# A change to a kernel

A Trainium2 kernel in raw Bass. Each change is traced through the code before it is run; then its result is given, and at the end why.

## The inputs

From the reference program:

~~~python
kernel_name = 'mk_dlrm_tower_d1_rec_r8_466c62'
~~~

The reference program's inputs, by name, type and shape:

~~~text
dense_ctx: float32 [512, 16]
ids: int32 [512, 32]
tbl_0: float32 [125000, 64]
tbl_1: float32 [125000, 64]
tbl_2: float32 [125000, 64]
tbl_3: float32 [1000, 64]
tbl_4: float32 [12500, 64]
tbl_5: float32 [12500, 64]
tbl_6: float32 [1250, 64]
tbl_7: float32 [12500, 64]
tbl_8: float32 [1250, 64]
tbl_9: float32 [1000, 64]
tbl_10: float32 [1000, 64]
tbl_11: float32 [1000, 64]
tbl_12: float32 [12500, 64]
tbl_13: float32 [1250, 64]
tbl_14: float32 [1250, 64]
tbl_15: float32 [1250, 64]
tbl_16: float32 [1000, 64]
tbl_17: float32 [12500, 64]
tbl_18: float32 [12500, 64]
tbl_19: float32 [12500, 64]
tbl_20: float32 [1250, 64]
tbl_21: float32 [1250, 64]
tbl_22: float32 [1250, 64]
tbl_23: float32 [1250, 64]
tbl_24: float32 [1000, 64]
tbl_25: float32 [1250, 64]
tbl_26: float32 [1250, 64]
tbl_27: float32 [1000, 64]
tbl_28: float32 [1000, 64]
tbl_29: float32 [1250, 64]
tbl_30: float32 [1250, 64]
tbl_31: float32 [1250, 64]
W_top1: float32 [208, 512]
b_top1: float32 [512]
W_top2: float32 [512, 256]
b_top2: float32 [256]
W_top3: float32 [256, 1]
L0_rec_w0: float32 [128, 1024]
L0_rec_b0: float32 [128]
L0_rec_w1: float32 [128, 2048]
L0_rec_b1: float32 [128]
~~~

## The kernel

This version passes the check below. Parts that the changes do not touch are left out, as marked.

~~~python
from contextlib import ExitStack
import concourse.bass as bass
from concourse import mybir
import numpy as np
F32 = mybir.dt.float32
F32R = mybir.dt.float32r
I32 = mybir.dt.int32
ALU = mybir.AluOpType
ACT = mybir.ActivationFunctionType
AX_X = mybir.AxisListType.X
P = 128
B, F, D = 512, 32, 64
H = 64
NC = B // P
NS = 8
N = NS * D
G = B // NS
GC = P // NS
T = 4
LAST = G - 1
REPEATS = 2
LAYER_2 = "ACBD"
HALF = dict(A=0, C=0, B=1, D=1)
SWAP = dict(A=0, C=1, B=0, D=1)
ZF, ZS = 5, 3
def mode(unit):
    name, g = unit
    if name in "PD" or g == 0:
        return "F"
    if g == LAST and name != "A":
        return "F" if name == "B" else "V"
    if name == "A" and g < 11 and g % 2:
        return "F"
    if name == "C" and g < 11:
        return "P" if g % 2 else "V"
    return "P"
def through_bank(unit):
    name, g = unit
    return name == "P" and g > 1 or name == "C" and 11 <= g < 43 or name == "D" and 11 <= g < LAST
JOINT = 20
NJ = F - JOINT
JOINT_GROUPS = 3
FIRST_BATCHES = [(0, 0, 12), (0, 12, 5), (0, 17, 3), (0, JOINT, NJ)]
REST = len(FIRST_BATCHES) - 1
STAGES = [JOINT_GROUPS, 7, GC]
PER_PERIOD = [[3] * 10 + [2], [2] * 16, [2] * 16]
LATER_BATCHES = [(c, sum(PER_PERIOD[c - 1][:i]), n) for c in range(1, NC) for i, n in enumerate(PER_PERIOD[c - 1])]
BATCHES = FIRST_BATCHES + LATER_BATCHES
BATCH_SEMS = 4
STORES = [sum(min(m, REPEATS) for n, (b, _, m) in enumerate(BATCHES) if b == c and n != REST) for c in range(NC)]
def gathered_count(n):
    return 16 * sum(BATCHES[i][2] for i in range(n % BATCH_SEMS, n + 1, BATCH_SEMS))
def batch_of(g):
    return len(FIRST_BATCHES) + g if g < len(LATER_BATCHES) else None
def period(g):
    if g < 0:
        return [("P", 0)]
    return [u for u in [("A", g), ("P", g + 1), ("C", g), ("B", g), ("D", g)] if u[1] < G]
UNITS = [u for g in range(-1, G) for u in period(g)]
WHOLE = [u for u in UNITS if mode(u) == "F"]
SPLIT = [u for u in UNITS if mode(u) != "F"]
LOW = {m: [u for u in SPLIT if mode(u) == m] for m in "PV"}
NTH = {u: i + 1 for i, u in enumerate(UNITS)}
NTH_WHOLE = {u: i + 1 for i, u in enumerate(WHOLE)}
NTH_SPLIT = {u: i + 1 for i, u in enumerate(SPLIT)}
BANKED = [u for u in UNITS if through_bank(u)]
NTH_BANKED = {u: i + 1 for i, u in enumerate(BANKED)}
OWN = "PD"
NTH_OWN = {u: i + 1 for name in OWN for i, u in enumerate(v for v in BANKED if v[0] == name)}
NTH_LOW = {u: i + 1 for m in "PV" for i, u in enumerate(LOW[m])}
WHOLE_NAMES = "PABCD"
SPLIT_NAMES = "ACB"
def slot(u):
    return (NTH[u] - 1) % ZF
def split_slot(u):
    return (NTH_SPLIT[u] - 1) % ZS
def pair_groups(q):
    if q == 0:
        return 0, 0
    return 2 * q - 1, min(2 * q, LAST)
def pair_of(g):
    return (g + 1) // 2, 0 if g % 2 or g == 0 else 1
def closing(g):
    if mode(("B", g)) != "F":
        return ("B", g)
    return ("C", g) if mode(("C", g)) != "F" else ("D", g)
def view(t, offset, dims, partitions=P):
    whole = t[:]
    return bass.AP(tensor=whole.tensor, offset=offset, ap=[[whole.ap[0][0], partitions]] + [list(d) for d in dims])
def dlrm_tower(nc, dense_ctx, ids, tables, W_top1, b_top1, W_top2, b_top2, W_top3, w0, b0, w1, b1,
               eye, out):
    with ExitStack() as ctx:
        def sb(name, shape, dt=F32):
            return ctx.enter_context(nc.sbuf_tensor(name, shape, dt))
        def ps(name, shape):
            return ctx.enter_context(nc.psum_tensor(name, shape, F32))
        def sem(name):
            return ctx.enter_context(nc.semaphore(name))
# ... lines 99 to 109 left out
        ids_joint = sb("ids_joint", [P, JOINT_GROUPS], I32)
        idx_joint = sb("idx_joint", [P, JOINT_GROUPS], I32)
        first_row = sb("first_row", [P, NS * NJ])
        first_rows = sb("first_rows", [P, 1])
        first_rows_int = sb("first_rows_int", [P, 1], I32)
        emb_joint = sb("emb_joint", [P, JOINT_GROUPS, D])
        pad = sb("pad", [P, 208])
        emb = sb("emb", [P, 2, F, D])
        xs = sb("xs", [P, 3 * T + 1, N])
        x0_pair = sb("x0_pair", [P, N])
        xt_pair = sb("xt_pair", [P, N])
        zf = sb("zf", [P, ZF, T, N])
        zh = sb("zh", [P, ZS, T, N], F32R)
        zl = sb("zl", [P, ZS, T, N], F32R)
# ... lines 124 to 139 left out
        wf = sb("wf", [P, len(WHOLE_NAMES), T, P])
# ... lines 141 to 170 left out
        xt_first = pzB[:]
        x_dram = nc.dram_tensor("x_dram", [NC, REPEATS * F, P * D], F32, kind="Internal")
        offsets = [sum(t.shape[0] for t in tables[JOINT:JOINT + j]) for j in range(NJ + 1)]
        table_joint = nc.dram_tensor("table_joint", [offsets[NJ], D], F32, kind="Internal")
        ids_in, consts_in, top_in, dense_in = sem("ids_in"), sem("consts_in"), sem("top_in"), sem("dense_in")
        ids_joint_in, tables_joined, rows_set, idx_joint_ready = sem("ids_joint_in"), sem("tables_joined"), sem("rows_set"), sem("idx_joint_ready")
        joint_gathered = [sem("joint_gathered%d" % k) for k in range(JOINT_GROUPS)]
        joint_stored = [sem("joint_stored%d" % k) for k in range(JOINT_GROUPS)]
        stage_stored = [sem("stage_stored%d" % k) for k in range(len(STAGES) - 1)]
        eye_in, w0_in, w1_in = sem("eye_in"), sem("w0_in"), sem("w1_in")
        gathered = [sem("gathered%d" % i) for i in range(BATCH_SEMS)]
        x_stored = [sem("x_stored%d" % c) for c in range(NC)]
        cleared, w0_doubled, w1_doubled, w_turned = sem("cleared"), sem("w0_doubled"), sem("w1_doubled"), sem("w_turned")
# ... lines 184 to 186 left out
        xd_in = [sem("xd_in0"), sem("xd_in1")]
        x0_ready = sem("x0_ready")
        turns_ready, x32_in, x32_last, x_spread = sem("turns_ready"), sem("x32_in"), sem("x32_last"), sem("x_spread")
        x32_cleared = sem("x32_cleared")
        x0_first_ready, first_tiles = sem("x0_first_ready"), sem("first_tiles")
        mult, hi, used_whole, used_split = sem("mult"), sem("hi"), sem("used_whole"), sem("used_split")
        lo = dict(V=sem("lo_v"), P=sem("lo_p"))
        bank_mult, bank_hi, bank_lo = sem("bank_mult"), sem("bank_hi"), sem("bank_lo")
        used_own = dict(P=sem("used_own_p"), D=sem("used_own_d"))
        s_mult, s_hi, s_lo = sem("s_mult"), sem("s_hi"), sem("s_lo")
        y1_ready, straight, swapped = sem("y1_ready"), sem("straight"), sem("swapped")
        dir1_ready, dir2_ready = sem("dir1_ready"), sem("dir2_ready")
        sum1_done, sum2_done, sums1_placed = sem("sum1_done"), sem("sum2_done"), sem("sums1_placed")
        top_mm, top_act = sem("top_mm"), sem("top_act")
        y_ready, y_out = sem("y_ready"), sem("y_out")
        def need_low(eng, u):
            eng.wait_ge(lo[mode(u)], NTH_LOW[u])
        def need_used(eng, u):
            if mode(u) == "F":
                eng.wait_ge(used_whole, NTH_WHOLE[u])
            else:
                eng.wait_ge(used_split, NTH_SPLIT[u])
        def bank_parts(u):
            if u[0] in OWN:
                return zhB[:, OWN.index(u[0])], zlB[:, OWN.index(u[0])]
            return zh[:, split_slot(u), 0], zl[:, split_slot(u), 0]
        def load_x32(eng, f, landed):
            eng.dma_start(x32[f:f + 1, :], emb[0:NS, 0, f, :]).then_inc(landed, 16)
        block = ctx.enter_context(nc.Block())
        @block.sync
        def _(sp):
            sp.dma_start(idx[:], ids.rearrange("(c p) f -> p c f", p=P)).then_inc(ids_in, 16)
            sp.dma_start(ident[:], eye).then_inc(eye_in, 16)
# ... lines 220 to 229 left out
            for j in range(NJ):
                sp.dma_start(table_joint[offsets[j]:offsets[j + 1], :], tables[JOINT + j]).then_inc(tables_joined, 16)
            def load_top():
                sp.dma_start(wt1a[H:P, :], W_top1[0:H, :]).then_inc(top_in, 16)
                sp.dma_start(wt1b[:], W_top1[H:H + P, :]).then_inc(top_in, 16)
                sp.dma_start(wt2[:], W_top2.rearrange("(k p) n -> p k n", p=P)).then_inc(top_in, 16)
                sp.dma_start(wt3[:], W_top3.rearrange("(k p) n -> p (k n)", p=P), allow_slow_non_contiguous=True).then_inc(top_in, 16)
                sp.dma_start(bt1[:], b_top1.rearrange("(k p) -> p k", p=P), allow_slow_non_contiguous=True).then_inc(top_in, 16)
                sp.dma_start(bt2[:], b_top2.rearrange("(k p) -> p k", p=P), allow_slow_non_contiguous=True).then_inc(top_in, 16)
                sp.wait_ge(cleared, 2)
                sp.dma_start(wt1a[0:16, :], W_top1[H + P:H + P + 16, :]).then_inc(top_in, 16)
            def store_batch(n):
                c, f, m = BATCHES[n]
                sp.wait_ge(gathered[n % BATCH_SEMS], gathered_count(n))
                if n < REST:
                    if n == 2:
                        sp.wait_ge(x32_cleared, 2)
                        load_x32(sp, f + m - 1, x32_last)
                    for i in range(REPEATS):
                        dst = x_dram[c, i * F + f:i * F + f + 1, :]
                        sp.dma_start(bass.AP(tensor=dst.tensor, offset=dst.offset, ap=[[D, NS * JOINT_GROUPS], [P * D, m], [1, D]]),
                                     emb[0:NS * JOINT_GROUPS, c, f:f + m, :]).then_inc(x_stored[c], 16)
                    return
                if m < REPEATS:
                    for i in range(m):
                        dst = x_dram[c, f + i:f + i + 1, :]
                        sp.dma_start(bass.AP(tensor=dst.tensor, offset=dst.offset, ap=[[D, P], [F * P * D, REPEATS], [1, D]]),
                                     view(emb, (c % 2 * F + f + i) * D, [[0, REPEATS], [1, D]])).then_inc(x_stored[c], 16)
                else:
                    for i in range(REPEATS):
                        dst = x_dram[c, i * F + f:i * F + f + 1, :]
                        sp.dma_start(bass.AP(tensor=dst.tensor, offset=dst.offset, ap=[[D, P], [P * D, m], [1, D]]),
                                     emb[:, c % 2, f:f + m, :]).then_inc(x_stored[c], 16)
            def store_stage(k):
                if k == 0:
                    for n in range(REST + 1):
                        sp.wait_ge(gathered[n], gathered_count(n))
                lo, hi = NS * STAGES[k], NS * STAGES[k + 1]
                for i in range(REPEATS):
                    dst = x_dram[0, i * F:i * F + 1, D * lo:D * lo + 1]
                    sp.dma_start(bass.AP(tensor=dst.tensor, offset=dst.offset, ap=[[D, hi - lo], [P * D, F], [1, D]]),
                                 emb[lo:hi, 0, :, :]).then_inc(stage_stored[k], 16)
            def store_joint(k):
                sp.wait_ge(joint_gathered[k], 16)
                if k == 0:
                    sp.dma_start(x32[JOINT:F, :], emb_joint[0:NS * NJ, 0]).then_inc(x32_last, 16)
                for i in range(REPEATS):
                    sp.dma_start(x_dram[0, i * F + JOINT:i * F + F, N * k:N * k + N], emb_joint[0:NS * NJ, k]).then_inc(joint_stored[k], 16)
            def rows(k, r):
                return x_dram[k // GC, r:r + 1, N * (k % GC):N * (k % GC) + N]
            def run_of_rows(k, r):
                src = rows(k, r)
                return bass.AP(tensor=src.tensor, offset=src.offset, ap=[[P * D, F], [1, N]])
            def load_x0(k):
                if k % GC == 0:
                    sp.wait_ge(x_stored[k // GC], 16 * STORES[k // GC])
                if k >= 2:
                    sp.wait_ge(x0_ready, k - 1)
                for j in range(4):
                    sp.dma_start(x0[F * j:F * j + F], run_of_rows(k, 0)).then_inc(x0_in, 16)
            def load_xt_pair(q):
                k = pair_groups(q)
                if k[1] % GC == 0:
                    sp.wait_ge(x_stored[k[1] // GC], 16 * STORES[k[1] // GC])
                if q >= 2:
                    sp.wait_ge(xt_copied, q - 1)
                for j in range(4):
                    sp.dma_start(xt_pair[F * j:F * j + F, :], run_of_rows(k[j // 2], 16)).then_inc(xt_pair_in, 16)
            def load_x0_pair(q):
                if q >= 2:
                    sp.wait_ge(s_mult, q)
                for j in range(4):
                    sp.dma_start(x0_pair[F * j:F * j + F, :], run_of_rows(pair_groups(q)[j // 2], 0)).then_inc(x0_pair_in, 16)
            def block_rows(k, j, t):
                src = rows(k, 4 * t + j)
                return bass.AP(tensor=src.tensor, offset=src.offset, ap=[[P * D, F], [4 * P * D, T], [1, N]])
            def load_xd(k):
                if k >= 2:
                    sp.wait_ge(mult, NTH["C", k - 2])
                    if through_bank(("C", k - 2)):
                        sp.wait_ge(bank_mult, NTH_BANKED["C", k - 2])
                for j in (0, 2, 1, 3):
                    sp.dma_start(xd[k % 2][F * j:F * j + F], block_rows(k, j, 0)).then_inc(xd_in[k % 2], 16)
            def load_xe(k):
                if k >= 1:
                    sp.wait_ge(mult, NTH["D", k - 1])
                for j in (0, 2, 1, 3):
                    sp.dma_start(xe[F * j:F * j + F], block_rows(k, j, T)).then_inc(xe_in, 16)
            for n in range(REST):
                store_batch(n)
            for k in range(JOINT_GROUPS):
                store_joint(k)
            sp.wait_ge(w_turned, 6)
            sp.wait_ge(x_stored[0], 16 * STORES[0])
            sp.wait_ge(joint_stored[0], 16 * REPEATS)
            load_xd(0)
            sp.wait_ge(joint_stored[1], 16 * REPEATS)
            load_x0(1)
            load_xd(1)
            sp.wait_ge(joint_stored[2], 16 * REPEATS)
            load_xt_pair(1)
            load_x0_pair(1)
            load_xe(0)
            load_x0(2)
            load_xd(2)
            load_xe(1)
            store_stage(0)
            sp.wait_ge(stage_stored[0], 16 * REPEATS)
            load_x0(3)
            load_xt_pair(2)
            load_xd(3)
            load_x0_pair(2)
            store_batch(batch_of(0))
            load_xe(2)
            store_stage(1)
            load_x0(4)
            for g in range(2, G):
                if g == 4:
                    sp.wait_ge(stage_stored[1], 16 * REPEATS)
                if g == 50:
                    load_top()
                if g + 2 < G:
                    if g % 2:
                        load_x0_pair(g // 2 + 2)
                    else:
                        load_xt_pair(g // 2 + 2)
                if g + 3 < G:
                    load_x0(g + 3)
                if g < G - 2:
                    load_xd(g + 2)
                if batch_of(g - 1) is not None:
                    store_batch(batch_of(g - 1))
                if g + 1 < G:
                    load_xe(g + 1)
            sp.wait_ge(y_ready, 1)
            sp.dma_start(out.rearrange("b a -> a b"), yrow).then_inc(y_out, 16)
            sp.wait_ge(y_out, 16)
        @block.gpsimd
        def _(pool):
            pool.wait_ge(ids_in, 16)
            def gather(n, i):
                c, first, m = BATCHES[n]
                if i >= m:
                    return
                f = first + i
                if i == 0 and c >= 2:
                    pool.wait_ge(x_stored[c - 2], 16 * STORES[c - 2])
                    if c == 2:
                        for stored in stage_stored:
                            pool.wait_ge(stored, 16 * REPEATS)
                if n == REST and i > 0:
                    pool.wait_ge(gathered[n], 16 * i)
                if i == 0 and n >= BATCH_SEMS:
                    pool.wait_ge(gathered[n % BATCH_SEMS], gathered_count(n - BATCH_SEMS))
                pool.indirect_dma_start(
                    out=emb[:, c % 2, f, :], out_offset=None, in_=tables[f],
                    in_offset=bass.IndirectOffsetOnAxis(ap=idx[:, c, f:f + 1], axis=0),
                ).then_inc(gathered[n % BATCH_SEMS], 16)
            def low(u):
                if mode(u) != "P":
                    return
                s, q = slot(u), split_slot(u)
                pool.wait_ge(hi, NTH_SPLIT[u])
                first = 1 if through_bank(u) else 0
                pool.tensor_tensor(zl[:, q, first:T], zf[:, s, first:T], zh[:, q, first:T].bitcast(F32), ALU.subtract).then_inc(lo["P"], 1)
            def gather_joint(k):
                if k == 0:
                    pool.wait_ge(idx_joint_ready, 1)
                    pool.wait_ge(tables_joined, 16 * NJ)
                pool.indirect_dma_start(
                    out=emb_joint[0:NS * NJ, k, :], out_offset=None, in_=table_joint[:],
                    in_offset=bass.IndirectOffsetOnAxis(ap=idx_joint[0:NS * NJ, k:k + 1], axis=0),
                ).then_inc(joint_gathered[k], 16)
            for n, (_, _, m) in enumerate(FIRST_BATCHES):
                if n == REST:
                    for k in range(JOINT_GROUPS):
                        gather_joint(k)
                for i in range(m):
                    gather(n, i)
            for g in range(G):
                n = batch_of(g)
                low(("A", g))
                if n is not None:
                    gather(n, 0)
                low(("C", g))
                if n is not None:
                    gather(n, 1)
                low(("B", g))
                if n is not None:
                    gather(n, 2)
        @block.scalar
        def _(act):
            act.wait_ge(eye_in, 16)
            act.activation(turns[:].rearrange("p (a f) -> p a f", a=2), view(ident, 0, [[0, 2], [1, F]], F), ACT.Copy).then_inc(turns_ready, 1)
            act.wait_ge(turns_ready, 1)
            act.wait_ge(x32_cleared, 2)
            for n, (first, step) in enumerate([(0, 0)] + [(4 * t, 1) for t in range(T)] + [(16, 0)]):
                act.activation(spreads[0:F, n].rearrange("p (j i) -> p j i", i=F), view(turns, first, [[step, 4], [1, F]], F),
                               ACT.Copy).then_inc(turns_ready, 1)
            act.wait_ge(w1_in, 16)
            act.activation(w1_ext.rearrange("p (h a f) -> p h a f", a=2, f=F),
                           w1_nat.rearrange("p (h a f) -> p h a f", a=1, f=F)
                           .to_broadcast([P, H, 2, F]), ACT.Copy).then_inc(w1_doubled, 1)
            act.wait_ge(w1_doubled, 1)
            for half in range(2):
                for swap in range(2):
                    for u in range(2):
                        group = w1_rot[:, 512 * (2 * half + swap):512 * (2 * half + swap) + 512]
                        act.activation(group.rearrange("p (s u i) -> p s u i", u=2, i=F)[:, :, u],
                                       view(zf, F * (u ^ swap) * 2 * F + 16 * half + u, [[2, 8], [2 * F + 1, F]]),
                                       ACT.Copy).then_inc(w1_doubled, 1)
            for b, name in enumerate("PACBD"):
                act.wait_ge(w_turned, b + 1)
                if name in WHOLE_NAMES:
                    act.activation(wf[:, WHOLE_NAMES.index(name)].rearrange("p t n -> p (t n)"), banks[b], ACT.Copy).then_inc(w_high, 1)
                if name in SPLIT_NAMES:
                    act.activation(wh[:, SPLIT_NAMES.index(name)].rearrange("p t n -> p (t n)"), banks[b], ACT.Copy).then_inc(w_high, 1)
                if name in OWN:
                    act.activation(whB[:, OWN.index(name)], banks[b][:, 0:P], ACT.Copy).then_inc(w_high, 1)
            act.wait_ge(w_turned, 6)
            act.wait_ge(cleared, 7)
            for half in range(2):
                rows = slice(H * half, H * half + H)
                act.activation(wS[rows, half], pzS[rows, 0:P], ACT.Copy).then_inc(w_high, 1)
            act.wait_ge(consts_in, 32)
            def copy_x0(k):
                act.wait_ge(x0_in, 64 * k)
                if k >= 2:
                    act.wait_ge(mult, NTH["P", k - 1])
                act.activation(px0[:], x0, ACT.Copy).then_inc(x0_ready, 1)
            def high(u):
                if mode(u) == "F":
                    return
                s, q, i = slot(u), split_slot(u), NTH_SPLIT[u]
                act.wait_ge(mult, NTH[u])
                if i > ZS:
                    act.wait_ge(used_split, i - ZS)
                first = 1 if through_bank(u) else 0
                act.activation(zh[:, q, first:T], zf[:, s, first:T], ACT.Copy).then_inc(hi, 1)
            def high_bank(u):
                if not through_bank(u):
                    return
                act.wait_ge(bank_mult, NTH_BANKED[u])
                if u[0] not in OWN:
                    act.wait_ge(used_split, NTH_SPLIT[u] - ZS)
                elif NTH_OWN[u] > 1:
                    act.wait_ge(used_own[u[0]], NTH_OWN[u] - 1)
                act.activation(bank_parts(u)[0], pzB[:], ACT.Copy).then_inc(bank_hi, 1)
            def copy_xt(q):
                act.wait_ge(xt_pair_in, 64 * q)
                act.wait_ge(s_lo, q)
                act.activation(pzS[:], xt_pair[:], ACT.Copy).then_inc(xt_copied, 1)
            def high_s(q):
                act.wait_ge(s_mult, q + 1)
                if q >= 1:
                    act.wait_ge(s_lo, q)
                act.activation(zS_high[:], pzS[:], ACT.Copy).then_inc(s_hi, 1)
            def finish_straight(k):
                act.wait_ge(y1_ready, k + 1)
                if k >= 1:
                    act.wait_ge(mult, NTH["B", k - 1])
                else:
                    act.wait_ge(w_low, 5)
                act.activation(hid[0:H, 0], py1[0:H], ACT.Relu, bias=bias0[0:H]).then_inc(straight, 1)
                act.activation(hid[H:P, 0], py1[0:H], ACT.Relu, bias=bias0[0:H]).then_inc(straight, 1)
            def finish_dir1(k):
                if k >= 2:
                    act.wait_ge(sum1_done, k // 2)
                half = slice(H * (k % 2), H * (k % 2) + H)
                act.activation(dir1[half, :], py1[H:P], ACT.Relu, bias=bias0[H:P]).then_inc(dir1_ready, 1)
            def place_sums_1(c):
                act.wait_ge(sum1_done, GC // 2 * (c + 1))
                for odd in range(2):
                    act.activation(view(zd, H * zd[:].ap[0][0] + P * c + NS * odd, [[2 * NS, GC // 2], [1, NS]], H),
                                   sums1[H * odd:H * odd + H, H * c:H * c + H].rearrange("p (j b) -> p j b", b=NS),
                                   ACT.Copy).then_inc(sums1_placed, 1)
            def finish_swapped(k):
                if k >= 1:
                    act.wait_ge(mult, NTH["D", k - 1])
                act.activation(hid[0:F, 1], py1[F:H], ACT.Relu, bias=bias0[F:H]).then_inc(swapped, 1)
                act.activation(hid[F:H, 1], py1[0:F], ACT.Relu, bias=bias0[0:F]).then_inc(swapped, 1)
                act.wait_ge(swapped, 3 * k + 2)
                act.activation(hid[H:P, 1], hid[0:H, 1], ACT.Copy).then_inc(swapped, 1)
            def finish_2(g):
                need_used(act, closing(g))
                act.activation(py2[:, g % 2], py2[:, g % 2], ACT.Relu, bias=bias1[:]).then_inc(dir2_ready, 1)
            _, f, m = FIRST_BATCHES[0]
            act.wait_ge(gathered[0], gathered_count(0))
            for b in range(NS):
                act.dma_start(x32[f:f + m, D * b:D * b + D], emb[b:b + 1, 0, f:f + m, :]).then_inc(x32_in, 16)
            _, f, m = FIRST_BATCHES[1]
            act.wait_ge(gathered[1], gathered_count(1))
            for i in range(m):
                load_x32(act, f + i, x32_in)
            _, f, m = FIRST_BATCHES[2]
            act.wait_ge(gathered[2], gathered_count(2))
            for i in range(m - 1):
                load_x32(act, f + i, x32_last)
            act.wait_ge(x_spread, 1)
            act.activation(x0_first[:], px0[:], ACT.Copy).then_inc(x0_first_ready, 1)
            high_s(0)
            copy_x0(1)
            finish_straight(0)
            finish_dir1(0)
            finish_swapped(0)
            for g in range(G):
                if g == 0:
                    copy_xt(1)
                high(("A", g))
                if g + 1 < G:
                    high_bank(("P", g + 1))
                    if g % 2 == 0:
                        high_s(g // 2 + 1)
                    if g != 1 and g + 2 < G:
                        copy_x0(g + 2)
                if g > 1 and g % 2 and g + 2 < G:
                    copy_xt(g // 2 + 2)
                high(("C", g))
                high_bank(("C", g))
                if g % GC == GC - 1:
                    place_sums_1(g // GC)
                if g >= 1:
# ... lines 552 to 555 left out
                if g + 1 < G:
                    if g > 0:
                        finish_straight(g + 1)
                    high_bank(("D", g))
                    finish_dir1(g + 1)
                    finish_swapped(g + 1)
                if g == 1:
                    copy_x0(3)
                    copy_xt(2)
            finish_2(LAST)
            act.wait_ge(top_in, 16 * 7)
            for m in range(4):
                act.wait_ge(top_mm, m + 1)
                act.activation(act1[:, m], top1[m], ACT.Relu, bias=bt1[:, m:m + 1]).then_inc(top_act, 1)
            for m in range(2):
                act.wait_ge(top_mm, 4 + m + 1)
                act.activation(act2[:, m], top2[m], ACT.Relu, bias=bt2[:, m:m + 1]).then_inc(top_act, 1)
            act.wait_ge(top_mm, 7)
            act.activation(yrow, py2[0:1, 0], ACT.Copy).then_inc(y_ready, 1)
        @block.vector
        def _(dve):
# ... lines 577 to 594 left out
            dve.wait_ge(w0_doubled, 5)
            dve.tensor_tensor(pair16[:, 1], sum16, pair16[:, 0].bitcast(F32), ALU.subtract).then_inc(w0_doubled, 1)
            dve.wait_ge(w0_doubled, 6)
            pair16_twice = pair16[:].bitcast(F32).rearrange("p (a w) n -> p a (w n)", a=1).to_broadcast([P, 2, F])
# ... lines 599 to 609 left out
            dve.tensor_reduce(first_rows[0:NS * NJ], first_row[0:NS * NJ], AX_X, ALU.add).then_inc(rows_set, 1)
            dve.wait_ge(rows_set, NJ + 2)
            dve.tensor_copy(first_rows_int[0:NS * NJ], first_rows[0:NS * NJ]).then_inc(rows_set, 1)
            dve.wait_ge(rows_set, NJ + 3)
            dve.wait_ge(ids_joint_in, 16 * JOINT_GROUPS)
            dve.tensor_tensor(idx_joint[0:NS * NJ], ids_joint[0:NS * NJ], first_rows_int[0:NS * NJ].to_broadcast([NS * NJ, JOINT_GROUPS]),
                              ALU.add).then_inc(idx_joint_ready, 1)
# ... lines 617 to 620 left out
            for b, name in enumerate("PACBD"):
                done += (name in WHOLE_NAMES) + (name in SPLIT_NAMES) + (name in OWN)
                if name in OWN:
                    dve.wait_ge(w_high, done)
                    dve.tensor_tensor(wlB[:, OWN.index(name)], banks[b][:, 0:P], whB[:, OWN.index(name)].bitcast(F32),
                                      ALU.subtract).then_inc(w_low, 1)
                if name in SPLIT_NAMES:
                    q = SPLIT_NAMES.index(name)
                    dve.wait_ge(w_high, done)
                    dve.tensor_tensor(wl[:, q].rearrange("p t n -> p (t n)"), banks[b],
                                      wh[:, q].rearrange("p t n -> p (t n)").bitcast(F32), ALU.subtract).then_inc(w_low, 1)
            dve.wait_ge(w_high, done + 2)
            dve.wait_ge(w_turned, 6)
            def products(u):
                name, g = u
                if NTH[u] > ZF:
                    prev = UNITS[NTH[u] - 1 - ZF]
                    if mode(prev) == "F":
                        need_used(dve, prev)
                    else:
                        need_low(dve, prev)
                if u == ("P", 0):
                    dve.wait_ge(x0_first_ready, 1)
                    for t in range(T):
                        dve.wait_ge(x_spread, t + 2)
                        part = dve.tensor_tensor(zf[:, slot(u), t], xd_first[t], x0_first[:], ALU.mult)
                        part.then_inc(mult if t == T - 1 else first_tiles, 1)
                    return
                if name == "P":
# ... lines 650 to 663 left out
                def bank_tile():
                    if NTH_BANKED[u] > 1:
                        dve.wait_ge(bank_lo, NTH_BANKED[u] - 1)
                    dve.tensor_tensor(pzB[:], left[:, 0], view(right, at, [[1, N]]), ALU.mult).then_inc(bank_mult, 1)
                def other_tiles():
                    dve.tensor_tensor(zf[:, slot(u), first:T], left[:, first:T], view(right, at, [[0, T - first], [1, N]]), ALU.mult).then_inc(mult, 1)
                if first and name != "C":
                    bank_tile()
# ... lines 672 to 676 left out
            def products_s(q):
                if q >= 1:
                    dve.wait_ge(xt_copied, q)
                    dve.wait_ge(x0_pair_in, 64 * q)
                    dve.tensor_tensor(pzS[:], pzS[:], x0_pair[:], ALU.mult).then_inc(s_mult, 1)
                else:
                    dve.wait_ge(x_spread, T + 2)
                    dve.tensor_tensor(pzS[:], xt_first, x0_first[:], ALU.mult).then_inc(s_mult, 1)
            def low_s(q):
                dve.wait_ge(s_hi, q + 1)
                if q >= 1:
                    dve.wait_ge(y1_ready, 2 * q - 1)
                dve.scalar_tensor_tensor(zS[:], pzS[:], low_rows[:], zS_high[:].bitcast(F32), ALU.mult, ALU.subtract).then_inc(s_lo, 1)
            def low_bank(u):
                if not through_bank(u):
                    return
                dve.wait_ge(bank_hi, NTH_BANKED[u])
                high_part, low_part = bank_parts(u)
                dve.tensor_tensor(low_part, pzB[:], high_part.bitcast(F32), ALU.subtract).then_inc(bank_lo, 1)
            def low(u):
                if mode(u) != "V":
                    return
                s, q = slot(u), split_slot(u)
                dve.wait_ge(hi, NTH_SPLIT[u])
                dve.tensor_tensor(zl[:, q], zf[:, s], zh[:, q].bitcast(F32), ALU.subtract).then_inc(lo["V"], 1)
            def sum_1(j):
                dve.wait_ge(dir1_ready, 2 * j + 2)
                dve.tensor_reduce(sums1[:, NS * j:NS * j + NS], dir1[:].rearrange("p (b d) -> p b d", d=D),
                                  AX_X, ALU.add).then_inc(sum1_done, 1)
            def sum_2(g):
                dve.wait_ge(dir2_ready, g + 1)
                dve.tensor_reduce(zsum2[:, NS * g:NS * g + NS], py2[:, g % 2].rearrange("p (b d) -> p b d", d=D),
                                  AX_X, ALU.add).then_inc(sum2_done, 1)
# ... lines 710 to 733 left out
        def _(pe):
# ... lines 735 to 748 left out
            def bank(u):
                return py1[:] if u[0] == "P" else py2[:, u[1] % 2]
            def main(u):
# ... lines 752 to 768 left out
                            pe.wait_ge(mult, 1)
                        mm = pe.matmul(y, wf[:, w, h], zf[:, s, h], start=first and h == first_tile, stop=ends and h == T - 1)
                    mm.then_inc(used_whole, 1)
                else:
                    q, w = split_slot(u), SPLIT_NAMES.index(name)
                    pe.wait_ge(hi, NTH_SPLIT[u])
                    for h in range(1, T + 1) if through_bank(u) else range(T):
                        if h == T:
                            h = 0
                            pe.wait_ge(bank_hi, NTH_BANKED[u])
                        pe.matmul(y, wh[:, w, h], zh[:, q, h], start=first and h == 0, stop=False)
                        pe.matmul(y, wl[:, w, h], zh[:, q, h], start=False, stop=False)
            def late(u):
                name, g = u
                if mode(u) == "F":
                    return
                q, w, y, ends = split_slot(u), SPLIT_NAMES.index(name), bank(u), closing(g) == u
                need_low(pe, u)
                if through_bank(u):
                    pe.wait_ge(bank_lo, NTH_BANKED[u])
                for h in range(T):
                    mm = pe.matmul(y, wh[:, w, h], zl[:, q, h], start=False, stop=ends and h == T - 1)
                mm.then_inc(used_split, 1)
            def main_own(u):
                if through_bank(u):
                    i = OWN.index(u[0])
                    pe.wait_ge(bank_hi, NTH_BANKED[u])
                    pe.matmul(bank(u), whB[:, i], zhB[:, i], start=False, stop=False)
                    pe.matmul(bank(u), wlB[:, i], zhB[:, i], start=False, stop=False)
            def late_own(u):
                if through_bank(u):
                    i = OWN.index(u[0])
                    pe.wait_ge(bank_lo, NTH_BANKED[u])
                    pe.matmul(bank(u), whB[:, i], zlB[:, i], start=False, stop=False).then_inc(used_own[u[0]], 1)
            def tail(k):
                q, half = pair_of(k)
                pe.wait_ge(s_lo, q + 1)
                pe.matmul(py1[:], wS[:, half], zS[:], start=False, stop=True).then_inc(y1_ready, 1)
            def top_1_begin(m):
                cols = slice(P * m, P * m + P)
                pe.matmul(top1[m], wt1a[:, cols], zd[:], start=True, stop=False)
            def top_1_end(m):
                pe.matmul(top1[m], wt1b[:, P * m:P * m + P], zsum2[:], start=False, stop=True).then_inc(top_mm, 1)
            pe.wait_ge(s_low, 1)
            pe.wait_ge(w_low, 5)
            def warm_up(n, bank):
                for i in range(n):
                    pe.matmul(bank, wf[:, 0, i % T], wf[:, 1].rearrange("p t n -> p (t n)"), start=True, stop=True)
            pe.wait_ge(turns_ready, 1 + T + 2)
            pe.wait_ge(gathered[2], gathered_count(2))
            warm_up(3, py1[:])
            pe.wait_ge(x32_in, 16 * (NS + 5))
            pe.wait_ge(x32_last, 16 * 4)
            for n, y in enumerate([px0[:]] + xd_first + [xt_first]):
# ... lines 823 to 863 left out
_SMALL = ["W_top1", "b_top1", "W_top2", "b_top2", "W_top3", "L0_rec_w0", "L0_rec_b0", "L0_rec_w1", "L0_rec_b1"]
_INS = ["dense_ctx", "ids"] + ["tbl_%d" % f for f in range(F)] + _SMALL
def kernel(**inputs):
# ... lines 867 to 872 left out
    for name, a in given.items():
        arrays["in_" + name] = a
        args[name] = nc.dram_tensor("in_" + name, a.shape, mybir.dt.from_np(a.dtype), kind="ExternalInput").ap()
    out = nc.dram_tensor("out_0", (B, 1), F32, kind="ExternalOutput").ap()
# ... lines 877 to 881 left out
~~~

## The check

Each version is built for the chip and then run in the instruction-level simulator with its race detector on. The run must end, and the outputs must be finite and agree with the reference within bounds. A version can fail by a data race, a semaphore race, a deadlock, NaN or inf, wrong values, a read of memory that it has not written, or a refusal by the build. The simulator fills memory that was never written with NaN and refuses most reads of bytes that still belong to an earlier tile.

## Change 1, to the kernel above

~~~diff
--- before.py
+++ after.py
@@ -29,7 +29,7 @@
         return "F"
     if g == LAST and name != "A":
         return "F" if name == "B" else "V"
-    if name == "A" and g < 11 and g % 2:
+    if name == "A" and g in (1, 3, 5):
         return "F"
     if name == "C" and g < 11:
         return "P" if g % 2 else "V"
@@ -37,13 +37,19 @@
 def through_bank(unit):
     name, g = unit
     return name == "P" and g > 1 or name == "C" and 11 <= g < 43 or name == "D" and 11 <= g < LAST
+def last_whole(unit):
+    name, g = unit
+    return name == "A" and g in (7, 9)
+def split_end(unit):
+    return T - 1 if last_whole(unit) else T
 JOINT = 20
 NJ = F - JOINT
-JOINT_GROUPS = 3
+JOINT_GROUPS = 5
 FIRST_BATCHES = [(0, 0, 12), (0, 12, 5), (0, 17, 3), (0, JOINT, NJ)]
 REST = len(FIRST_BATCHES) - 1
-STAGES = [JOINT_GROUPS, 7, GC]
-PER_PERIOD = [[3] * 10 + [2], [2] * 16, [2] * 16]
+STAGES = [JOINT_GROUPS, 10, GC]
+PER_PERIOD = [[4] * 5 + [3] * 4, [2] * 16, [2] * 16]
+FIRST_LATER = 2
 LATER_BATCHES = [(c, sum(PER_PERIOD[c - 1][:i]), n) for c in range(1, NC) for i, n in enumerate(PER_PERIOD[c - 1])]
 BATCHES = FIRST_BATCHES + LATER_BATCHES
 BATCH_SEMS = 4
@@ -51,7 +57,7 @@
 def gathered_count(n):
     return 16 * sum(BATCHES[i][2] for i in range(n % BATCH_SEMS, n + 1, BATCH_SEMS))
 def batch_of(g):
-    return len(FIRST_BATCHES) + g if g < len(LATER_BATCHES) else None
+    return len(FIRST_BATCHES) + g - FIRST_LATER if 0 <= g - FIRST_LATER < len(LATER_BATCHES) else None
 def period(g):
     if g < 0:
         return [("P", 0)]
@@ -67,6 +73,7 @@
 NTH_BANKED = {u: i + 1 for i, u in enumerate(BANKED)}
 OWN = "PD"
 NTH_OWN = {u: i + 1 for name in OWN for i, u in enumerate(v for v in BANKED if v[0] == name)}
+NTH_LAST_WHOLE = {u: i + 1 for i, u in enumerate(v for v in UNITS if last_whole(v))}
 NTH_LOW = {u: i + 1 for m in "PV" for i, u in enumerate(LOW[m])}
 WHOLE_NAMES = "PABCD"
 SPLIT_NAMES = "ACB"
@@ -113,7 +120,7 @@
         first_rows = sb("first_rows", [P, 1])
         first_rows_int = sb("first_rows_int", [P, 1], I32)
         emb_joint = sb("emb_joint", [P, JOINT_GROUPS, D])
-        pad = sb("pad", [P, 208])
+        pad = sb("pad", [P, 72])
         emb = sb("emb", [P, 2, F, D])
         xs = sb("xs", [P, 3 * T + 1, N])
         x0_pair = sb("x0_pair", [P, N])
@@ -190,6 +197,7 @@
         x32_cleared = sem("x32_cleared")
         x0_first_ready, first_tiles = sem("x0_first_ready"), sem("first_tiles")
         mult, hi, used_whole, used_split = sem("mult"), sem("hi"), sem("used_whole"), sem("used_split")
+        used_last = sem("used_last")
         lo = dict(V=sem("lo_v"), P=sem("lo_p"))
         bank_mult, bank_hi, bank_lo = sem("bank_mult"), sem("bank_hi"), sem("bank_lo")
         used_own = dict(P=sem("used_own_p"), D=sem("used_own_d"))
@@ -210,6 +218,8 @@
             if u[0] in OWN:
                 return zhB[:, OWN.index(u[0])], zlB[:, OWN.index(u[0])]
             return zh[:, split_slot(u), 0], zl[:, split_slot(u), 0]
+        def store_joint_rows(eng, k, i):
+            eng.dma_start(x_dram[0, i * F + JOINT:i * F + F, N * k:N * k + N], emb_joint[0:NS * NJ, k]).then_inc(joint_stored[k], 16)
         def load_x32(eng, f, landed):
             eng.dma_start(x32[f:f + 1, :], emb[0:NS, 0, f, :]).then_inc(landed, 16)
         block = ctx.enter_context(nc.Block())
@@ -273,8 +283,8 @@
                 sp.wait_ge(joint_gathered[k], 16)
                 if k == 0:
                     sp.dma_start(x32[JOINT:F, :], emb_joint[0:NS * NJ, 0]).then_inc(x32_last, 16)
-                for i in range(REPEATS):
-                    sp.dma_start(x_dram[0, i * F + JOINT:i * F + F, N * k:N * k + N], emb_joint[0:NS * NJ, k]).then_inc(joint_stored[k], 16)
+                for i in range(1 if k < 2 else REPEATS):
+                    store_joint_rows(sp, k, i)
             def rows(k, r):
                 return x_dram[k // GC, r:r + 1, N * (k % GC):N * (k % GC) + N]
             def run_of_rows(k, r):
@@ -317,7 +327,7 @@
                     sp.dma_start(xe[F * j:F * j + F], block_rows(k, j, T)).then_inc(xe_in, 16)
             for n in range(REST):
                 store_batch(n)
-            for k in range(JOINT_GROUPS):
+            for k in range(2):
                 store_joint(k)
             sp.wait_ge(w_turned, 6)
             sp.wait_ge(x_stored[0], 16 * STORES[0])
@@ -326,28 +336,26 @@
             sp.wait_ge(joint_stored[1], 16 * REPEATS)
             load_x0(1)
             load_xd(1)
+            store_joint(2)
+            load_xe(0)
             sp.wait_ge(joint_stored[2], 16 * REPEATS)
             load_xt_pair(1)
             load_x0_pair(1)
-            load_xe(0)
             load_x0(2)
-            load_xd(2)
-            load_xe(1)
-            store_stage(0)
-            sp.wait_ge(stage_stored[0], 16 * REPEATS)
-            load_x0(3)
-            load_xt_pair(2)
-            load_xd(3)
-            load_x0_pair(2)
-            store_batch(batch_of(0))
-            load_xe(2)
-            store_stage(1)
-            load_x0(4)
-            for g in range(2, G):
-                if g == 4:
+            for k in range(3, JOINT_GROUPS):
+                store_joint(k)
+            for k in range(3, JOINT_GROUPS):
+                sp.wait_ge(joint_stored[k], 16 * REPEATS)
+            for g in range(G):
+                if g == 2:
+                    store_stage(0)
+                    sp.wait_ge(stage_stored[0], 16 * REPEATS)
+                if g == 6:
                     sp.wait_ge(stage_stored[1], 16 * REPEATS)
                 if g == 50:
                     load_top()
+                if g == 0:
+                    load_xd(g + 2)
                 if g + 2 < G:
                     if g % 2:
                         load_x0_pair(g // 2 + 2)
@@ -355,10 +363,12 @@
                         load_xt_pair(g // 2 + 2)
                 if g + 3 < G:
                     load_x0(g + 3)
-                if g < G - 2:
+                if 0 < g < G - 2:
                     load_xd(g + 2)
-                if batch_of(g - 1) is not None:
+                if g >= 1 and batch_of(g - 1) is not None:
                     store_batch(batch_of(g - 1))
+                if g == 3:
+                    store_stage(1)
                 if g + 1 < G:
                     load_xe(g + 1)
             sp.wait_ge(y_ready, 1)
@@ -377,8 +387,8 @@
                     if c == 2:
                         for stored in stage_stored:
                             pool.wait_ge(stored, 16 * REPEATS)
-                if n == REST and i > 0:
-                    pool.wait_ge(gathered[n], 16 * i)
+                if n == REST and i > 1:
+                    pool.wait_ge(gathered[n], 16 * (i - 1))
                 if i == 0 and n >= BATCH_SEMS:
                     pool.wait_ge(gathered[n % BATCH_SEMS], gathered_count(n - BATCH_SEMS))
                 pool.indirect_dma_start(
@@ -390,8 +400,8 @@
                     return
                 s, q = slot(u), split_slot(u)
                 pool.wait_ge(hi, NTH_SPLIT[u])
-                first = 1 if through_bank(u) else 0
-                pool.tensor_tensor(zl[:, q, first:T], zf[:, s, first:T], zh[:, q, first:T].bitcast(F32), ALU.subtract).then_inc(lo["P"], 1)
+                first, end = 1 if through_bank(u) else 0, split_end(u)
+                pool.tensor_tensor(zl[:, q, first:end], zf[:, s, first:end], zh[:, q, first:end].bitcast(F32), ALU.subtract).then_inc(lo["P"], 1)
             def gather_joint(k):
                 if k == 0:
                     pool.wait_ge(idx_joint_ready, 1)
@@ -404,7 +414,7 @@
                 if n == REST:
                     for k in range(JOINT_GROUPS):
                         gather_joint(k)
-                for i in range(m):
+                for i in range(m - 6 if n == REST else m):
                     gather(n, i)
             for g in range(G):
                 n = batch_of(g)
@@ -414,9 +424,16 @@
                 low(("C", g))
                 if n is not None:
                     gather(n, 1)
+                if g == 1:
+                    for i in range(NJ - 6, NJ - 3):
+                        gather(REST, i)
                 low(("B", g))
+                if g == 1:
+                    for i in range(NJ - 3, NJ):
+                        gather(REST, i)
                 if n is not None:
                     gather(n, 2)
+                    gather(n, 3)
         @block.scalar
         def _(act):
             act.wait_ge(eye_in, 16)
@@ -464,8 +481,8 @@
                 act.wait_ge(mult, NTH[u])
                 if i > ZS:
                     act.wait_ge(used_split, i - ZS)
-                first = 1 if through_bank(u) else 0
-                act.activation(zh[:, q, first:T], zf[:, s, first:T], ACT.Copy).then_inc(hi, 1)
+                first, end = 1 if through_bank(u) else 0, split_end(u)
+                act.activation(zh[:, q, first:end], zf[:, s, first:end], ACT.Copy).then_inc(hi, 1)
             def high_bank(u):
                 if not through_bank(u):
                     return
@@ -525,11 +542,14 @@
             act.wait_ge(gathered[2], gathered_count(2))
             for i in range(m - 1):
                 load_x32(act, f + i, x32_last)
+            for k in range(2):
+                act.wait_ge(joint_gathered[k], 16)
+                store_joint_rows(act, k, 1)
             act.wait_ge(x_spread, 1)
             act.activation(x0_first[:], px0[:], ACT.Copy).then_inc(x0_first_ready, 1)
             high_s(0)
+            finish_straight(0)
             copy_x0(1)
-            finish_straight(0)
             finish_dir1(0)
             finish_swapped(0)
             for g in range(G):
@@ -540,9 +560,9 @@
                     high_bank(("P", g + 1))
                     if g % 2 == 0:
                         high_s(g // 2 + 1)
-                    if g != 1 and g + 2 < G:
+                    if g + 2 < G:
                         copy_x0(g + 2)
-                if g > 1 and g % 2 and g + 2 < G:
+                if g % 2 and g + 2 < G:
                     copy_xt(g // 2 + 2)
                 high(("C", g))
                 high_bank(("C", g))
@@ -559,9 +579,6 @@
                     high_bank(("D", g))
                     finish_dir1(g + 1)
                     finish_swapped(g + 1)
-                if g == 1:
-                    copy_x0(3)
-                    copy_xt(2)
             finish_2(LAST)
             act.wait_ge(top_in, 16 * 7)
             for m in range(4):
@@ -639,6 +656,8 @@
                         need_used(dve, prev)
                     else:
                         need_low(dve, prev)
+                    if last_whole(prev):
+                        dve.wait_ge(used_last, NTH_LAST_WHOLE[prev])
                 if u == ("P", 0):
                     dve.wait_ge(x0_first_ready, 1)
                     for t in range(T):
@@ -772,12 +791,14 @@
                 else:
                     q, w = split_slot(u), SPLIT_NAMES.index(name)
                     pe.wait_ge(hi, NTH_SPLIT[u])
-                    for h in range(1, T + 1) if through_bank(u) else range(T):
+                    for h in range(1, T + 1) if through_bank(u) else range(split_end(u)):
                         if h == T:
                             h = 0
                             pe.wait_ge(bank_hi, NTH_BANKED[u])
                         pe.matmul(y, wh[:, w, h], zh[:, q, h], start=first and h == 0, stop=False)
                         pe.matmul(y, wl[:, w, h], zh[:, q, h], start=False, stop=False)
+                    if last_whole(u):
+                        pe.matmul(y, wf[:, WHOLE_NAMES.index(name), T - 1], zf[:, s, T - 1], start=False, stop=False).then_inc(used_last, 1)
             def late(u):
                 name, g = u
                 if mode(u) == "F":
@@ -786,7 +807,7 @@
                 need_low(pe, u)
                 if through_bank(u):
                     pe.wait_ge(bank_lo, NTH_BANKED[u])
-                for h in range(T):
+                for h in range(split_end(u)):
                     mm = pe.matmul(y, wh[:, w, h], zl[:, q, h], start=False, stop=ends and h == T - 1)
                 mm.then_inc(used_split, 1)
             def main_own(u):
~~~

### Trace

1. The diff, in order.
- `mode`: A is "F" only at g = 1, 3, 5 (and 0), so A7 and A9 become "P".
- `last_whole`, `split_end`: A7 and A9 split tiles 0..2 and keep tile 3 whole.
- `JOINT_GROUPS` 3→5, `STAGES` [5,10,16], `PER_PERIOD[0]` nine batches, `FIRST_LATER = 2` in `batch_of`.
- `NTH_LAST_WHOLE`, semaphore `used_last`; `pad` 208→72.
- `store_joint_rows`: shared by SP and ACT; SP stores only i = 0 for k < 2.
- SP: the prologue and the loop from g = 0 are reordered.
- Pool: the REST throttle goes from `16 * i` to `16 * (i - 1)`; the last six REST gathers move to g = 1; `gather(n, 3)` is added.
- Pool `low`, ACT `high`: end at `split_end`.
- ACT: two joint stores, `finish_straight(0)` before `copy_x0(1)`, `copy_x0(3)` and `copy_xt(2)` earlier in g = 1.
- DVE: wait on `used_last`. PE: tile 3 by `wf`/`zf`, `late` shortened.

2. A7/A9. ACT writes zh tiles 0..2 after `mult`, Pool writes zl 0..2, and `late` reads only `range(split_end(u))`, so stale tile 3 of zh or zl is not read. PE's tile-3 matmul reads zf after `hi`, whose producer waited on `mult`; that chain orders the read. `wf` has an A entry and both its operands are F32. Can DVE overwrite zf slot s first? The slot returns five units later; there DVE takes `need_low(dve, prev)` and `used_last` at 1 or 2. PE reaches `main` of A7 on `hi`, which needs nothing of A8, so there is no cycle.

3. Accumulation of A7/A9. `start` is at h == 0, still emitted. `stop=ends and h == T - 1` never fires for h ≤ 2, but `closing(7)` is B, so `ends` is false for A. `mm.then_inc(used_split, 1)` sits on h = 2, the last zl/zh read, and the whole matmul is earlier in `main`. TensorE matmuls complete in program order by the Trainium skill's TensorE page. The order of `main` and `late` calls is left out; the `NTH_*` maps are recomputed from the same modes.

4. Space. emb_joint grows by 2·64·4 = 512 bytes, ids_joint and idx_joint by 8 each: 528. `pad` shrinks by 136·4 = 544. The total falls by 16 bytes before padding. No printed line reads `pad`; closed as far as printed.

5. Joint groups 3 and 4. The pool gathers k = 0..4 before REST, each on its own `joint_gathered[k]`. `idx_joint` has five columns and DVE waits 16·5 on `ids_joint_in`; the loads are in left-out lines. Stores for k = 0, 1 come one from SP and one from ACT, both after `joint_gathered[k]`; loads wait for all 32. Both increments are needed, so the total is unambiguous. The DRAM halves i = 0 and i = 1 are disjoint rows.

6. Are rows loaded before storage? Prologue: xd(0) after joint 0; x0(1), xd(1) after joint 1; xt_pair(1), groups 1 and 2, after joint 2. At g = 0: xd(2), xt_pair(2) with groups 3, 4, x0(3). At g = 1: x0_pair(2) with 3, 4, x0(4), xd(3). All lie below 5 and follow the waits on joints 3 and 4. At g = 2 stage 0 (columns 40..79) is awaited before xt_pair(3), groups 5 and 6. Group 10 is first read by xt_pair(5) at g = 6, after `stage_stored[1]`. These close.

7. Later batches. Nine batches sum to 4·5 + 3·4 = 32 features. Pool gathers at g = 2..10, SP stores at g = 3..11; group 16 is first needed at g = 12. Chunk 2 gathers g = 11..26, stored by 27, needed at 28; chunk 3 stored by 43, needed at 44. For chunk 1 `STORES` is 18. `gather(n, 3)` returns when m is 2 or 3.

8. Deadlock around g = 1? SP at g = 2 waits for 192 on `gathered[3]`, whose last gathers sit either side of `low(("B", 1))`. That needs B1's `hi`, hence B1's product; group 1 data and xd(2) are loaded before SP's g = 2. ACT's `copy_x0(3)` needs P2's mult and x0(3), loaded at g = 0. `copy_xt(2)` needs s_lo 2 and xt_pair(2), also loaded at g = 0. `finish_straight(0)` needs y1_ready 1, which the printed waits do not tie to `copy_x0(1)`. The printed lines show no cycle; DVE's main sequence is left out.

9. px0 and pzS. `copy_x0(3)` still waits for `mult` of P2, whose bank tile is issued before its other tiles. `copy_xt(2)` still waits for `s_lo` 2, after DVE's last read of pzS. Both keep the order with readers that the printed lines name.

10. The REST throttle. Each gather does `.then_inc(gathered[3], 16)`. Before the change, gather i followed a wait for 16·i with exactly i gathers issued: everything outstanding had to finish. Now gather 0 and gather 1 are issued with no wait. Gather 2 waits for 16 while 32 is outstanding; gather 5 waits for 64 with 80 outstanding; gather 6 at g = 1 waits for 80 with 96; gather 11 for 160 with 176. Can different increments meet this wait? At gather 2, all of gather 0, or shares of 0 and 1 mixed, bring the count to 16.

11. Does something order gathers 0 and 1? Both leave from Pool's queue, but the Trainium skill's DMA page says that two DMAs through the same engine are not ordered and that nothing orders DMAs across the 16 engines; it warns of exactly two DMAs in flight on one semaphore, where a partial threshold passes early. No other wait lies between them. The other printed DMA waits require a full total or are gated to one load in flight: four rotating `gathered`, one `joint_gathered` per k, two `xd_in`.

12. Does it damage data? The wait protects no bytes: each gather writes its own emb column, and `store_stage(0)` waits for the full 192. Values would therefore be right; the fault is the ambiguous wait itself. Whether the detector treats one Pool queue's completions as ordered is not shown.

13. Weighing. The split, stages, batches and space close on printed lines. The remaining fault is `pool.wait_ge(gathered[n], 16 * (i - 1))`, met on every schedule from the third REST gather. The forecast is a semaphore race, with a pass possible if completions on that queue count as ordered.

Verdict before the run: it fails with a semaphore race (chance of passing: 36 in 100).

### Result

The version failed with a semaphore race.

~~~text
SemaphoreRace: Pool (I-1648) waits for semaphore $126 gathered3 >= 16, which can be met by Pool (I-1642) (incremented it to 16) and also by Pool (I-1645) (incremented it to 32): on hardware the wait may pass after either.
~~~

## Trying a fix

Steps 10 and 11 found it: I-1648 is REST gather 2, waiting for gathered3 >= 16 while I-1642 and I-1645, gathers 0 and 1, are both outstanding. Waiting for every issued gather removes the ambiguity; only the throttle needs undoing, and no other printed wait shares it.

~~~diff
--- before.py
+++ after.py
@@ -388,6 +388,6 @@
                         for stored in stage_stored:
                             pool.wait_ge(stored, 16 * REPEATS)
-                if n == REST and i > 1:
-                    pool.wait_ge(gathered[n], 16 * (i - 1))
+                if n == REST and i > 0:
+                    pool.wait_ge(gathered[n], 16 * i)
                 if i == 0 and n >= BATCH_SEMS:
                     pool.wait_ge(gathered[n % BATCH_SEMS], gathered_count(n - BATCH_SEMS))
~~~

Gather i now waits for 16 * i with exactly i REST gathers issued, so the wait counts every outstanding increment, and the next one is ordered after it. The total of 192, the semaphores and the space stay as they were. The six late gathers wait only on earlier gathers, so no cycle arises. The remaining risk is a second fault, such as a deadlock in the reordered start, which the first may have hidden. Chance of passing: 80 in 100.

The patched version passed the check.

The run confirms that a throttle counting all issued gathers clears the message and that no second fault in the check was hidden; the patched version was not run on a chip. The patch cures the fault but adds more order than needed: it gives up the change's overlap of two REST gathers, which two semaphores taken in turn could have kept. The rest of the change stays. No other printed place needs mending.

## Why change 1 failed

Where the wait is for DMAs still in flight, a threshold names a definite set of completions only if it equals all increments issued before the wait, or if the others are ordered after the wait or after those it counts. The check applies this rule. In the passing kernel `16 * i` met it. Only the checker objects here: the partial wait guards no bytes. No chip run shows it.

The trace in hindsight. The forecast was right; steps 10 and 11 decided it. Recounted: 528 bytes of growth against 544 removed, 32 features in nine batches, 64 of 80 at gather 5, 80 of 96 at gather 6, 160 of 176 at gather 11. The result settles the doubt of steps 12 and 13 for this wait: the checker does not take the increments of gathers 0 and 1 on `gathered[3]` as ordered, although both leave from Pool's queue. Steps 3, 5 and 8 rest partly on left-out lines: the order of `main` and `late` calls, the `ids_joint` loads and DVE's main sequence. The patched version passed with all of these parts in place, so the check found no fault in them. Step 12's claim of right values for the failing version was not run.

To carry over. When a throttle is loosened to leave one more DMA in flight, compare each wait's threshold with all increments issued on that semaphore before it. If the threshold is smaller and an increment that it does not count is not ordered after those that it counts, give each in-flight slot its own semaphore, as the DMA page of the Trainium skill says, or wait for the full count and give up the overlap.
